# A change to a kernel

A Trainium2 kernel in raw Bass. Each change is traced through the code before it is run; then its result is given, and at the end why.

## The inputs

From the reference program:

~~~python
kernel_name = 'mk_adj_resnorm_d2_adj_512_899bd4'
~~~

The reference program's inputs, by name, type and shape:

~~~text
x: float32 [32, 512, 512]
adj: float32 [512, 512]
L0_gnn_weight: float32 [512, 512]
L0_gnn_bias: float32 [512]
L1_gnn_w_qkv: float32 [512, 1536]
L1_gnn_w_proj: float32 [512, 512]
L1_gnn_b_proj: float32 [512]
L1_gnn_ln_gamma: float32 [512]
L1_gnn_ln_beta: float32 [512]
~~~

## The kernel

This version passes the check below. Parts that the changes do not touch are left out, as marked.

~~~python
from contextlib import ExitStack
import concourse.bass as bass
from concourse import mybir
F32 = mybir.dt.float32
F32R = mybir.dt.float32r
BF16 = mybir.dt.bfloat16
ALU = mybir.AluOpType
ACT = mybir.ActivationFunctionType
P = 128
EPS = 1e-5
MASKED = -1.0e30
def graph_layers(nc, x, adj, w0, b0, wqkv, wproj, bproj, gamma, beta, out):
    B, N, D = x.shape
    T = N // P
    HEAD = 64
    PAIRS = D // (2 * HEAD)
# ... lines 17 to 21 left out
    def rows(m):
        return m.rearrange("(t p) d -> p t d", p=P)
    def f32(ap):
        return ap.bitcast(F32)
    with ExitStack() as whole:
        def keep(name, shape, dt):
            return whole.enter_context(nc.sbuf_tensor(name, shape, dt))
        w_hi = keep("w_hi", [P, 4, T, D], F32R)
        w_lo = keep("w_lo", [P, 4, T, D], F32R)
        mask_bias = keep("mask_bias", [P, T, N], BF16)
        bproj_row = keep("bproj_row", [P, D], F32)
        gamma_row = keep("gamma_row", [P, D], F32)
        ident = whole.enter_context(nc.sbuf_tensor("ident", [P, P], F32, side="right"))
# ... lines 35 to 39 left out
        psum = [whole.enter_context(nc.psum_tensor(f"bank{i}", [P, 512], F32)) for i in range(8)]
        def load_u_turned(sp, b):
            for j in range(T):
                cols = slice(j * P, (j + 1) * P)
                sp.dma_start(f32(xt_hi[:, :, cols]), uth_dram[b, j]).then_inc(xt_loaded, 16)
                sp.dma_start(f32(xt_lo[:, :, cols]), utl_dram[b, j]).then_inc(xt_loaded, 16)
        with ExitStack() as first:
            def sb(name, shape, dt):
                return first.enter_context(nc.sbuf_tensor(name, shape, dt))
            def sem(name):
                return whole.enter_context(nc.semaphore(name))
# ... lines 51 to 86 left out
            with nc.Block() as block:
                @block.sync
                def _(sp):
                    sp.dma_start(adj_in[:], rows(adj)).then_inc(adj_loaded, 16)
                    sp.dma_start(x_in[:], rows(x[0])).then_inc(x_loaded, 16)
                    sp.dma_start(w0_in[:], rows(w0)).then_inc(w0_loaded, 16)
# ... lines 93 to 98 left out
                def _(pool):
                    pool.memset(half_neg[:], -0.5)
                    pool.memset(ident[:], 0.0).then_inc(ident_made, 1)
# ... lines 102 to 114 left out
                def _(act):
                    for m in range(T):
                        act.wait_ge(adj_turned, m + 1)
                        act.activation(adjt_hi[:, m, :], psum[m][:], ACT.Copy).then_inc(adjt_hi_made, 1)
                @block.vector
                def _(dve):
                    dve.wait_ge(adj_loaded, 16)
                    dve.tensor_scalar(mask_bias[:], adj_in[:], 0.0, MASKED, ALU.is_equal, ALU.mult)
                    for m in range(T):
                        dve.wait_ge(adjt_hi_made, m + 1)
                        dve.tensor_tensor(adjt_lo[:, m, :], psum[m][:], f32(adjt_hi[:, m, :]), ALU.subtract)\
# ... lines 126 to 149 left out
            yz_bank = psum[0:4]
            turn_bank = psum[4:6]
            block = whole.enter_context(nc.Block())
            @block.sync
            def _(sp):
                def store_ut(b, j):
                    cols = slice(j * P, (j + 1) * P)
                    sp.wait_ge(utlo_made, b * 4 + (j + 1))
                    sp.dma_start(uth_dram[b, j], f32(ut_hi[:, :, cols])).then_inc(ut_stored[j], 16)
                    sp.dma_start(utl_dram[b, j], f32(ut_lo[:, :, cols])).then_inc(ut_stored[j], 16)
                def store_ub(b):
                    sp.wait_ge(ub_made, b * 4 + 4)
                    sp.dma_start(rows(ub_dram[b]), ub[:]).then_inc(ub_stored, 16)
                def load_x(b):
                    sp.wait_ge(xb_made, b * 4)
                    sp.dma_start(x_in[:], rows(x[b])).then_inc(x_loaded, 16)
                def more_w(first):
                    for g in range(first, first + T):
                        sp.wait_ge(wlo_made, g - 3)
                        load_w(sp, g)
                def batch(b, first=False, last=False):
                    if not last:
                        load_x(b + 1)
                    if not first:
# ... lines 174 to 176 left out
                    if isinstance(b, int) and b < 2:
# ... lines 178 to 185 left out
                    if isinstance(b, int) and b == 0:
                        more_w(8)
                batch(0, first=True)
# ... lines 189 to 199 left out
            def _(pool):
                def add_beta(b, j, first):
                    pool.wait_ge(u_made, b * 4 + (j + 1))
                    if j == 0 and not first:
                        pool.wait_ge(ub_stored, b * 16)
                    pool.tensor_tensor(ub[:, j, :], u[:, j, :], beta_row[:], ALU.add).then_inc(ub_made, 1)
                def add_b0(b, j):
                    pool.wait_ge(xlo_made, b * 4 + (j + 1))
                    if not (isinstance(b, int) and b == 0):
                        pool.wait_ge(res_made, b * 4 + (j - 3))
                    pool.tensor_tensor(xb[:, j, :], x_in[:, j, :], b0_row[:], ALU.add).then_inc(xb_made, 1)
                def batch(b, first=False, last=False):
# ... lines 212 to 217 left out
                    for j in range(T):
                        add_beta(b, j, first)
# ... lines 220 to 223 left out
                batch(0, first=True)
# ... lines 225 to 228 left out
            def _(pe):
                def y(b, j, first=False):
                    bank = yz_bank[j]
                    if not first:
                        pe.wait_ge(res_made, b * 4 + (j - 3))
                    n = 0
                    for a, c in ((x_hi, adjt_hi), (x_hi, adjt_lo), (x_lo, adjt_hi)):
                        if j == 0 and c is adjt_hi:
                            pe.wait_ge(xhi_made if a is x_hi else xlo_made, b * 4 + 4)
# ... lines 238 to 242 left out
                def z(b, j):
                    bank = yz_bank[j]
                    if isinstance(b, int) and b == 0 and j == 0:
                        pe.wait_ge(w0lo_made, T)
                    for m in range(T):
                        if j == 0:
                            pe.wait_ge(ylo_made, b * 4 + (m + 1))
                        for i, (a, c) in enumerate(((yt_hi, w0_hi), (yt_hi, w0_lo), (yt_lo, w0_hi))):
# ... lines 251 to 253 left out
                def turn(b, j, free=True):
                    pe.wait_ge(u_made, b * 4 + (j + 1))
                    if free:
                        pe.wait_ge(utlo_made, b * 4 + (j - 1))
                    for d in range(T):
                        last = pe.transpose(turn_bank[j % 2][:, d * P:(d + 1) * P], u[:, j, d * P:(d + 1) * P],
                                            ident[:])
                    last.then_inc(u_turned, 1)
                def batch(b, first=False):
                    y(b, 0, first)
                    if not first:
                        turn(b - 1, 2)
                    y(b, 1, first)
                    if not first:
                        turn(b - 1, 3)
                    y(b, 2, first)
                    y(b, 3, first)
# ... lines 271 to 273 left out
                    turn(b, 0, free=not first)
                    z(b, 3)
                    turn(b, 1, free=not first)
                batch(0, first=True)
                with pe.Fori(1, B, 1) as b:
                    batch(b)
            def last_turn(pe, j):
                pe.wait_ge(u_made, (B - 1) * 4 + (j + 1))
                pe.wait_ge(utlo_made, (B - 1) * 4 + (j - 1))
                for d in range(T):
                    last = pe.transpose(turn_bank[j % 2][:, d * P:(d + 1) * P], u[:, j, d * P:(d + 1) * P],
                                        ident[:])
                last.then_inc(u_turned, 1)
            @block.scalar
            def _(act):
                def x_hi_part(b):
                    act.wait_ge(x_loaded, b * 16 + 16)
                    for m in range(T):
                        act.activation(x_hi[:, m, :], x_in[:, m, :], ACT.Copy).then_inc(xhi_made, 1)
                def y_hi_part(b, j):
                    act.wait_ge(yz_done, b * 8 + (j + 1))
                    act.activation(yt_hi[:, j, :], yz_bank[j][:], ACT.Copy).then_inc(yhi_made, 1)
# ... lines 296 to 299 left out
                def ut_hi_part(b, j):
                    act.wait_ge(u_turned, b * 4 + (j + 1))
                    if not (isinstance(b, int) and b == 0):
                        act.wait_ge(ut_stored[j], b * 32)
                    act.activation(ut_hi[:, :, j * P:(j + 1) * P],
                                   turn_bank[j % 2][:].rearrange("p (d n) -> p d n", d=T), ACT.Copy)\
                        .then_inc(uthi_made, 1)
                def w0_hi_part():
                    act.wait_ge(w0_loaded, 16)
                    for m in range(T):
                        act.activation(w0_hi[:, m, :], w0_in[:, m, :], ACT.Copy).then_inc(w0hi_made, 1)
                def w_hi_part(b, g):
                    if isinstance(b, int) and b < 2:
                        g += 8 * b
                        act.wait_ge(w_loaded[g % T], 16 * (g // T + 1))
                        act.activation(w_hi[:, g // T, g % T, :], w_in[:, g % T, :], ACT.Copy)\
                            .then_inc(whi_made, 1)
                def batch(b, first=False, last=False):
                    for j in range(T):
                        y_hi_part(b, j)
                        w_hi_part(b, j)
                        if not first and j < 2:
# ... lines 322 to 324 left out
                    if not first:
# ... lines 326 to 339 left out
                batch(0, first=True)
# ... lines 341 to 347 left out
            def _(dve):
                def x_lo_part(b, m):
                    dve.wait_ge(xhi_made, b * 4 + (m + 1))
                    dve.tensor_tensor(x_lo[:, m, :], x_in[:, m, :], f32(x_hi[:, m, :]), ALU.subtract)\
                        .then_inc(xlo_made, 1)
                def y_lo_part(b, j):
                    dve.wait_ge(yhi_made, b * 4 + (j + 1))
                    dve.tensor_tensor(yt_lo[:, j, :], yz_bank[j][:], f32(yt_hi[:, j, :]), ALU.subtract)\
                        .then_inc(ylo_made, 1)
                def row_stats(b, j, free=True):
# ... lines 358 to 361 left out
                    dve.tensor_tensor(res[:, j % 2, :], yz_bank[j][:], xb[:, j, :], ALU.add)\
# ... lines 363 to 369 left out
                    dve.tensor_scalar(var_eps[:, j:j + 1], mean_var[:, j, 1:2], EPS, None, ALU.add)\
# ... lines 371 to 375 left out
                def ut_lo_part(b, j):
                    dve.wait_ge(uthi_made, b * 4 + (j + 1))
                    cols = slice(j * P, (j + 1) * P)
                    dve.tensor_tensor(ut_lo[:, :, cols], turn_bank[j % 2][:].rearrange("p (d n) -> p d n", d=T),
                                      f32(ut_hi[:, :, cols]), ALU.subtract).then_inc(utlo_made, 1)
                def w0_lo_part():
                    for m in range(T):
                        dve.wait_ge(w0hi_made, m + 1)
                        dve.tensor_tensor(w0_lo[:, m, :], w0_in[:, m, :], f32(w0_hi[:, m, :]), ALU.subtract)\
                            .then_inc(w0lo_made, 1)
                def w_lo_part(b, g):
                    if isinstance(b, int) and b < 2:
                        g += 8 * b
                        dve.wait_ge(whi_made, g + 1)
                        dve.tensor_tensor(w_lo[:, g // T, g % T, :], w_in[:, g % T, :],
                                          f32(w_hi[:, g // T, g % T, :]), ALU.subtract).then_inc(wlo_made, 1)
                def batch(b, first=False, last=False):
                    for j in range(T):
                        y_lo_part(b, j)
                        w_lo_part(b, j)
                        if not first and j < 2:
# ... lines 397 to 400 left out
                    row_stats(b, 0, free=not first)
# ... lines 402 to 404 left out
                    row_stats(b, 1, free=not first)
# ... lines 406 to 421 left out
                batch(0, first=True)
# ... lines 423 to 428 left out
        with ExitStack() as second:
            def sb(name, shape, dt):
                return second.enter_context(nc.sbuf_tensor(name, shape, dt))
            def sem(name):
                return second.enter_context(nc.semaphore(name))
            q_hi = sb("q_hi", [P, PAIRS, N], F32R)
            q_lo = sb("q_lo", [P, PAIRS, N], F32R)
            k_hi = sb("k_hi", [P, PAIRS, N], F32R)
            k_lo = sb("k_lo", [P, PAIRS, N], F32R)
            v = sb("v", [P, T, 2 * PAIRS, 2, HEAD], F32R)
            probs = sb("probs", [P, 2, 2, N], F32)
            pt_hi = sb("pt_hi", [P, 2, T, N], F32R)
            pt_lo = sb("pt_lo", [P, 2, T, N], F32R)
            ot_hi = sb("ot_hi", [P, PAIRS, N], F32R)
            ot_lo = sb("ot_lo", [P, PAIRS, N], F32R)
# ... lines 444 to 447 left out
            bias_row = sb("bias_row", [P, 4, 2], F32)
            sums = sb("sums", [P, 4, 2], F32)
            inv_sums = sb("inv_sums", [P, 4, 2], F32)
            stats = sb("o_stats", [P, T, 2, 6], F32)
            mean_var = sb("o_mean_var", [P, T, 2, 2], F32)
# ... lines 453 to 464 stand in the diff
            inv_made = sem("inv_made")
            probs_made = sem("probs_made")
            probs_turned = sem("probs_turned")
            pthi_made = sem("pthi_made")
            ptlo_made = sem("ptlo_made")
            pv_done = sem("pv_done")
            ot_half = sem("ot_half")
            ot_summed = sem("ot_summed")
            othi_made = sem("othi_made")
            otlo_made = sem("otlo_made")
            qk_done = sem("qk_done")
            qkhi_made = sem("qkhi_made")
            qklo_made = sem("qklo_made")
            v_done = sem("v_done")
            vhi_made = sem("vhi_made")
            vlo_made = sem("vlo_made")
            proj_done = sem("proj_done")
            o_made = sem("o_made")
# ... lines 483 to 489 left out
            gamma_done = sem("gamma_done")
            t_made = sem("t_made")
            o_added = sem("o_added")
            u_loaded = sem("u_loaded")
            last_u_loaded = sem("last_u_loaded")
# ... lines 495 to 507 stand in the diff
                return o[:, n, :], ub[:]
            def row_at(k, steps):
                return steps.index(k) if k in steps else None
            def output_at(b, k, j):
                if j == 1 and k == 5:
                    return None
                if k % T == j or (j == 1 and k == 7):
                    return (b - 1, PAIRS - 1) if k < T else (b, k // T - 1)
                return None
            @block.sync
            def _(sp):
                def load_xt(b):
                    sp.wait_ge(v_done, b * 4)
# ... lines 521 to 525 left out
                def finish(b, last=False):
# ... lines 527 to 530 left out
                    for n in range(0 if last else T - 1, T):
                        sp.wait_ge(y_made, b * 4 + (n - 3))
                        if not last and not (isinstance(b, int) and b == B - 1):
# ... lines 534 to 541 left out
                sp.wait_ge(v_done, B * 4)
# ... lines 543 to 548 left out
            def _(pool):
                def normalise(b, k):
                    pool.wait_ge(inv_made, b * STEPS + (k + 1))
                    strip, rest = slice(0, STRIP), slice(STRIP, N)
                    pool.tensor_tensor(probs[:, k % 2, 0, strip], probs[:, k % 2, 0, strip],
                                       inv_sums[:, k % 4, 0:1].to_broadcast((P, STRIP)), ALU.mult)
                    for a, cols in ((0, rest), (1, slice(0, N))):
                        pool.tensor_scalar(probs[:, k % 2, a, cols], probs[:, k % 2, a, cols],
                                           inv_sums[:, k % 4, a:a + 1], 0.0, ALU.mult, ALU.add)\
                            .then_inc(probs_made, 1)
# ... lines 559 to 562 left out
                def add_ub(n):
# ... lines 564 to 566 left out
                    pool.tensor_tensor(t_row, t_row, ub_row, ALU.add).then_inc(u_added, 1)
                def scale_and_add(b, n):
                    pool.wait_ge(z_made, b * 4 + (n - 3))
                    pool.tensor_tensor(t[:], t[:], gamma_row[:], ALU.mult).then_inc(gamma_done, 1)
                    pool.wait_ge(u_loaded, b * 64 + 16 * (n - 3))
                    pool.tensor_tensor(o[:, n, :], o[:, n, :], ub[:], ALU.add).then_inc(ub_added, 1)
                def add_z(b, n):
                    pool.wait_ge(gamma_done, b * 4 + (n - 3))
                    pool.wait_ge(ub_added, b * 4 + (n - 3))
# ... lines 576 to 587 stand in the diff
                            power(b, row_at(k, O_STEP), 0)
                normalise(0, 0)
                batch(0, last_part=False)
                with pool.Fori(1, B - 1, 1) as b:
                    batch(b)
                batch(B - 1, more=False)
# ... lines 594 to 600 left out
            @block.tensor
            def _(pe):
                def scores(b, k):
                    pair, n = k // T % PAIRS, k % T
# ... lines 605 to 725 stand in the diff
                batch(B - 1, more=False)
                project(B, 0, 48)
            @block.scalar
            def _(act):
                def exponent(b, k):
                    for a in range(2):
                        act.wait_ge(max_found, b * 32 + (2 * k + a + 1))
                        act.activation(probs[:, k % 2, a, :], probs[:, k % 2, a, :], ACT.Exp,
# ... lines 734 to 759 stand in the diff
                    if p == 0 and not (isinstance(b, int) and b == 0):
                        act.wait_ge(proj_done, b * 4)
                    act.activation(ot_hi[:, p, :], ot[:], ACT.Copy).then_inc(othi_made, 1)
                def scaled(b, n):
                    act.wait_ge(shift_made[0], b * 4 + (n - 3))
                    if not (isinstance(b, int) and b == 1 and n == 0):
# ... lines 766 to 772 left out
                def unit_hi(b, k, i, more):
                    if k // T == 0:
                        v_hi_part(b, i)
                    elif k // T >= 2 and more:
                        qk_hi_part(b + 1, (k // T - 2) * 4 + i)
# ... lines 778 to 787 stand in the diff
                            scaled(b, row_at(k, Z_STEP))
                        if output_at(b, k, 1) and (last_part or k >= T):
# ... lines 790 to 801 stand in the diff
                    qk_hi_part(0, i)
                for j in range(T):
                    act.wait_ge(l0_ut_stored[j], 32 * B)
                batch(0, last_part=False)
                with act.Fori(1, B - 1, 1) as b:
                    batch(b)
                batch(B - 1, more=False)
                ot_halves(B - 1, PAIRS - 1)
                ot_hi_part(B - 1, PAIRS - 1)
                for n in range(T):
                    result(B, n)
            @block.vector
            def _(dve):
                def masked_max(b, k, waited=False):
# ... lines 816 to 847 stand in the diff
                    dve.wait_ge(othi_made, b * 4 + (p + 1))
                    dve.tensor_tensor(ot_lo[:, p, :], ot[:], f32(ot_hi[:, p, :]), ALU.subtract)\
                        .then_inc(otlo_made, 1)
                def statistics(b, n, i, rows_of):
# ... lines 852 to 856 left out
                    dve.tensor_scalar(var_eps[:, n, i:i + 1], mean_var[:, n, i, 1:2], EPS, None, ALU.add)\
                        .then_inc(eps_added[i], 1)
                def row_shift(b, n, i):
                    dve.wait_ge(rstd_made[i], b * 4 + (n - 3))
# ... lines 861 to 870 stand in the diff
                def add_layernorm(n):
                    t_row = rows_of(B, n)[0]
                    dve.scalar_tensor_tensor(out=t_row, in0=o[:, n, :], scalar=mean_var[:, n, 0, 0:1],
                                             in1=gamma_row[:], op0=ALU.subtract, op1=ALU.mult)\
                        .then_inc(t_made, 1)
                    dve.wait_ge(rstd_made[0], B * 4 + (n - 3))
                    dve.wait_ge(t_made, n + 1)
                    dve.scalar_tensor_tensor(out=t_row, in0=t_row, scalar=rstd[:, n, 0:1], in1=o[:, n, :],
                                             op0=ALU.mult, op1=ALU.add).then_inc(o_added, 1)
# ... lines 880 to 923 stand in the diff
                for i in range(4, 2 * PAIRS):
                    qk_lo_part(0, i)
                dve.wait_ge(l0_ub_stored, 16 * B)
                batch(0, last_part=False)
# ... lines 928 to 930 left out
                batch(B - 1, more=False)
                ot_sum(B - 1, PAIRS - 1)
                ot_lo_part(B - 1, PAIRS - 1)
                for i in range(T + 3):
                    if i < T:
                        add_bproj(B, i)
# ... lines 937 to 961 left out
~~~

## The check

Each version is built for the chip and then run in the instruction-level simulator with its race detector on. The run must end, and the outputs must be finite and agree with the reference within bounds. A version can fail by a data race, a semaphore race, a deadlock, NaN or inf, wrong values, a read of memory that it has not written, or a refusal by the build. The simulator fills memory that was never written with NaN and refuses most reads of bytes that still belong to an earlier tile.

## Change 1, to the kernel above

~~~diff
--- before.py
+++ after.py
@@ -453,12 +453,17 @@
             var_eps = sb("o_var_eps", [P, T, 2], F32)
             rstd = sb("o_rstd", [P, T, 2], F32)
             shift = sb("o_shift", [P, T, 2], F32)
-            s_bank, t_bank, g_bank = (psum[0:2], psum[2:4]), psum[4:6], psum[6:8]
-            o_bank = g_bank
+            s_bank, t_bank, o_bank = psum[0:2], psum[2:4], psum[4:6]
+            g_bank = psum[6:8] + o_bank
+            TOP, BOTTOM = slice(0, HEAD), slice(HEAD, P)
             STEPS = PAIRS * T
             STRIP = 32
             l0_res_made, l0_utlo_made, l0_ub_made = res_made, utlo_made, ub_made
             l0_ub_stored, l0_ut_stored = ub_stored, ut_stored
+            v_half = sem("v_half")
+            proj_half = sem("proj_half")
+            qk_half = sem("qk_half")
+            pv_half = sem("pv_half")
             scores_made = sem("scores_made")
             max_found = sem("max_found")
             exp_made = sem("exp_made")
@@ -495,13 +500,19 @@
             u_added = sem("u_added")
             y_made = sem("y_made")
             y_stored = sem("y_stored")
-            O_STEP = [4, 5, 6, 7]
-            Z_STEP = [5, 7, 9, 11]
-            S_STEP = [8, 11, 12, 13]
-            FILL = [20, 12, 16, 0]
-            BEFORE = [sum(FILL[:n]) for n in range(T)]
-            assert sum(FILL) == 48
-            assert S_STEP[-1] + 2 < STEPS
+            O_STEP = [6, 7, 9, 11]
+            Z_STEP = [7, 9, 11, 12]
+            S_STEP = [9, 11, 13, 14]
+            FILL = [(4, 10), (5, 9), (5, 7)]
+            EARLY = (4, 2, 2)
+            BEFORE = [sum(EARLY) + sum(sum(f) for f in FILL[:n]) for n in range(T - 1)]
+            assert sum(EARLY) + sum(sum(f) for f in FILL) == 48
+            assert S_STEP[-1] + 1 < STEPS
+            def turned(i):
+                return t_bank[i][:].rearrange("p (a m n) -> p a m n", a=2, m=T)
+            def turned_into(rows, k, i):
+                first = k % T * P + i * HEAD
+                return rows[:, :, :, first:first + HEAD]
             def rows_of(b, n):
                 if isinstance(b, int) and b == B:
                     return probs[:, n // 2, n % 2, :], f32(xt_lo[:, n, :])
@@ -576,12 +587,12 @@
                     pool.tensor_tensor(o[:, n, :], o[:, n, :], t[:], ALU.add).then_inc(u_added, 1)
                 def batch(b, last_part=True, more=True):
                     for k in range(STEPS):
+                        if last_part and row_at(k - 1, Z_STEP) is not None:
+                            add_z(b, row_at(k - 1, Z_STEP))
                         if last_part and row_at(k - 1, S_STEP) is not None:
                             power(b, row_at(k - 1, S_STEP), 1)
                         if k + 1 < STEPS or more:
                             normalise(b, k + 1)
-                        if last_part and row_at(k - 1, Z_STEP) is not None:
-                            add_z(b, row_at(k - 1, Z_STEP))
                         if last_part and row_at(k, Z_STEP) is not None:
                             scale_and_add(b, row_at(k, Z_STEP))
                         if last_part and row_at(k, O_STEP) is not None:
@@ -605,121 +616,183 @@
                     if n == 0:
                         pe.wait_ge(qklo_made, (b + k // STEPS) * 8 + (2 * pair + 2))
                     parts = ((q_hi, k_hi), (q_hi, k_lo), (q_lo, k_hi))
-                    for a in range(2):
-                        if not (isinstance(b, int) and b * STEPS + k < 2):
-                            pe.wait_ge(max_found, b * 32 + (2 * k + a - 3))
+                    if not (isinstance(b, int) and b * STEPS + k == 0):
+                        pe.wait_ge(max_found, b * 32 + 2 * k)
                     for i, (l, r) in enumerate(parts):
                         for a in range(2):
                             h = slice(a * HEAD, (a + 1) * HEAD)
-                            last = pe.matmul(s_bank[k % 2][a][:], l[h, pair, n * P:(n + 1) * P], r[h, pair, :],
+                            last = pe.matmul(s_bank[a][:], l[h, pair, n * P:(n + 1) * P], r[h, pair, :],
                                              start=i == 0, stop=i == 2)
                             if i == 2:
                                 last.then_inc(scores_made, 1)
-                def turn(b, k):
+                def ready_to_turn(b, k):
+                    pe.wait_ge(probs_made, b * 32 + (2 * k + 2))
+                    if not (isinstance(b, int) and b * STEPS + k == 0):
+                        pe.wait_ge(ptlo_made, b * 32 + 2 * k)
+                def turn(k):
                     for a in range(2):
-                        pe.wait_ge(probs_made, b * 32 + (2 * k + a + 1))
-                        if not (isinstance(b, int) and b * STEPS + k == 0):
-                            pe.wait_ge(ptlo_made, b * 32 + (2 * k + a - 1))
                         for m in range(T):
-                            last = pe.transpose(t_bank[a][:, m * P:(m + 1) * P],
-                                                probs[:, k % 2, a, m * P:(m + 1) * P], ident[:])
-                        last.then_inc(probs_turned, 1)
-                def attend_v(b, p, last_part, more):
-                    for a in range(2):
-                        pe.wait_ge(pthi_made, b * 32 + (8 * p + 7 + a))
-                        if p == 0:
-                            if a == 0:
-                                pe.wait_ge(vlo_made, b * 4 + 4)
-                        elif p == 1 and last_part:
-                            pe.wait_ge(o_made, b * 4 + (a - 1))
-                        elif p >= 2 and more:
-                            pe.wait_ge(qklo_made, b * 8 + (4 * (p - 2) + a + 11))
-                        else:
-                            pe.wait_ge(ot_summed, b * 8 + (2 * p + a - 1))
-                        for part in (pt_hi, pt_lo):
-                            if part is pt_lo:
-                                pe.wait_ge(ptlo_made, b * 32 + (8 * p + 7 + a))
-                            for m in range(T):
-                                w = v[:, m, 2 * p + a, :, :].rearrange("p s d -> p (s d)")
-                                last = pe.matmul(o_bank[a][:], w, part[:, a, m, :],
-                                                 start=part is pt_hi and m == 0, stop=part is pt_lo and m == T - 1)
-                        last.then_inc(pv_done, 1)
-                def qk_matmuls(b, first, count, begin=False):
+                            for i, h in enumerate((TOP, BOTTOM)):
+                                cols = slice((a * T + m) * HEAD, (a * T + m + 1) * HEAD)
+                                last = pe.transpose(t_bank[i][:, cols], probs[h, k % 2, a, m * P:(m + 1) * P],
+                                                    ident[h, h])
+                                if a == 1 and m == T - 1:
+                                    last.then_inc(probs_turned, 1)
+                def attend_v(b, p, run):
+                    if run == 1:
+                        pe.wait_ge(pv_half, b * 8 + (2 * p + 2))
+                    for part in (pt_hi, pt_lo):
+                        if run == 0:
+                            pe.wait_ge(pthi_made if part is pt_hi else ptlo_made, b * 32 + (8 * p + 8))
+                        for m in range(T):
+                            first, end = part is pt_hi and m == 0, part is pt_lo and m == T - 1
+                            if run == 1 and end:
+                                if p < PAIRS - 1:
+                                    ready_to_turn(b, 4 * p + 4)
+                                elif not (isinstance(b, int) and b == B - 1):
+                                    ready_to_turn(b + 1, 0)
+                            for a, h in ((run, TOP), (1 - run, BOTTOM)):
+                                w = v[h, m, 2 * p + a, :, :].rearrange("p s d -> p (s d)")
+                                last = pe.matmul(o_bank[a][:], w, part[h, a, m, :], start=run == 0 and first,
+                                                 stop=run == 1 and end)
+                                if end:
+                                    last.then_inc(pv_done if run else pv_half, 1)
+                def half_pair(banks, left, right, run, first, end):
+                    top = pe.matmul(banks[run][:], left[run][TOP], right[run][TOP], start=run == 0 and first,
+                                    stop=run == 1 and end)
+                    bottom = pe.matmul(banks[1 - run][:], left[1 - run][BOTTOM], right[1 - run][BOTTOM],
+                                       start=run == 0 and first, stop=run == 1 and end)
+                    return top, bottom
+                def qk_matmuls(b, first, count):
+                    begin = isinstance(b, int) and b == 0
                     for g in range(first, first + count):
-                        i, (m, s) = g // 12, divmod(g % 12, 3)
+                        i, run, (m, s) = g // 24 * 2, g // 12 % 2, divmod(g % 12, 3)
                         if g == 0:
                             pe.wait_ge(xt_loaded, b * 128 + 128)
-                        if g % 12 == 0:
-                            if i % 4 >= 2 or (begin and i >= 2):
-                                pe.wait_ge(qklo_made, b * 8 + (i - 1))
-                            elif not begin:
-                                pe.wait_ge(ot_summed, b * 8 + (i // 4 * 2 + i % 4 - 5))
-                        pair, w = i // 2, i % 2
+                        if g % 24 == 0:
+                            if begin:
+                                if i == 2:
+                                    pe.wait_ge(l0_utlo_made, 4 * B)
+                                elif i >= 4:
+                                    pe.wait_ge(qklo_made, i - 2)
+                            elif i == 0:
+                                if isinstance(b, int) and b == 1:
+                                    pe.wait_ge(vlo_made, 2)
+                                else:
+                                    pe.wait_ge(o_made, b * 4 - 6)
+                            elif i == 4:
+                                pe.wait_ge(qklo_made, b * 8 + 2)
+                            else:
+                                pe.wait_ge(ot_summed, b * 8 + (i // 2 - 5))
+                        elif g % 12 == 0:
+                            pe.wait_ge(qk_half, b * 8 + (i + 2))
                         a, c = ((w_hi, xt_hi), (w_hi, xt_lo), (w_lo, xt_hi))[s]
-                        last = pe.matmul(g_bank[i % 2][:], a[:, w, m, pair * P:(pair + 1) * P], c[:, m, :],
-                                         start=g % 12 == 0, stop=g % 12 == 11)
+                        pair = i // 2
+                        pieces = half_pair([g_bank[i % 4], g_bank[i % 4 + 1]],
+                                           [a[:, w, m, pair * P:(pair + 1) * P] for w in range(2)], [c[:, m, :]] * 2,
+                                           run, g % 12 == 0, g % 12 == 11)
                         if g % 12 == 11:
-                            last.then_inc(qk_done, 1)
+                            for piece in pieces:
+                                piece.then_inc(qk_done if run else qk_half, 1)
                 def v_matmuls(b, first, count):
                     for g in range(first, first + count):
-                        n, (m, s) = g // 12, divmod(g % 12, 3)
-                        if g % 12 == 0:
-                            if n >= 2:
-                                pe.wait_ge(vlo_made, b * 4 + (n - 1))
-                            elif isinstance(b, int) and b == 0:
-                                pe.wait_ge(qklo_made, 7 + n)
+                        n, run, (m, s) = g // 24 * 2, g // 12 % 2, divmod(g % 12, 3)
+                        if g % 24 == 0:
+                            if isinstance(b, int) and b == 0:
+                                pe.wait_ge(qklo_made, 6 + n)
+                            elif n == 0:
+                                pe.wait_ge(qklo_made, b * 8 + 6)
                             else:
-                                pe.wait_ge(ot_summed, b * 8 + (n - 1))
+                                pe.wait_ge(ot_summed, b * 8)
+                        elif g % 12 == 0:
+                            pe.wait_ge(v_half, b * 4 + (n + 2))
                         a, c = ((xt_hi, w_hi), (xt_hi, w_lo), (xt_lo, w_hi))[s]
-                        last = pe.matmul(g_bank[n % 2][:], a[:, m, n * P:(n + 1) * P], c[:, 2, m, :],
-                                         start=g % 12 == 0, stop=g % 12 == 11)
+                        pieces = half_pair([g_bank[n], g_bank[n + 1]],
+                                           [a[:, m, (n + w) * P:(n + w + 1) * P] for w in range(2)],
+                                           [c[:, 2, m, :]] * 2, run, g % 12 == 0, g % 12 == 11)
                         if g % 12 == 11:
-                            last.then_inc(v_done, 1)
+                            for piece in pieces:
+                                piece.then_inc(v_done if run else v_half, 1)
                 def project(b, first, count):
                     for g in range(first, first + count):
-                        n, (p, s) = g // 12, divmod(g % 12, 3)
-                        if g % 12 == 0:
-                            if n >= 2:
-                                pe.wait_ge(o_made, b * 4 + (n - 5))
-                            elif isinstance(b, int) and b == B:
-                                pe.wait_ge(ot_summed, b * 8 + (n - 1))
-                            else:
-                                pe.wait_ge(ot_summed, b * 8 + (n + 1))
-                        if n == 0 and s == 0 and p >= PAIRS - 2:
-                            pe.wait_ge(otlo_made, b * 4 + (p - 3))
+                        n, run, (p, s) = g // 24 * 2, g // 12 % 2, divmod(g % 12, 3)
+                        if g % 24 == 0:
+                            if n == 0:
+                                pe.wait_ge(otlo_made, b * 4)
+                                if not (isinstance(b, int) and b == B):
+                                    pe.wait_ge(vlo_made, b * 4 + 2)
+                            elif not (isinstance(b, int) and b == B):
+                                pe.wait_ge(ot_summed, b * 8 + 2)
+                        elif g % 12 == 0:
+                            pe.wait_ge(proj_half, b * 4 + (n - 2))
                         a, c = ((ot_hi, w_hi), (ot_hi, w_lo), (ot_lo, w_hi))[s]
-                        last = pe.matmul(g_bank[n % 2][:], a[:, p, n * P:(n + 1) * P], c[:, 3, p, :],
-                                         start=g % 12 == 0, stop=g % 12 == 11)
+                        pieces = half_pair([g_bank[n], g_bank[n + 1]],
+                                           [a[:, p, (n + w) * P:(n + w + 1) * P] for w in range(2)],
+                                           [c[:, 3, p, :]] * 2, run, g % 12 == 0, g % 12 == 11)
                         if g % 12 == 11:
-                            last.then_inc(proj_done, 1)
+                            for piece in pieces:
+                                piece.then_inc(proj_done if run else proj_half, 1)
                 def batch(b, last_part=True, more=True):
-                    for k in range(STEPS):
-                        turn(b, k)
-                        if k % 2:
-                            for ahead in (k + 2, k + 3):
-                                if ahead < STEPS or more:
-                                    scores(b, ahead)
-                        group, part = divmod(k, T)
+                    def fill(group, first, count):
                         if group == 0:
-                            v_matmuls(b, BEFORE[part], FILL[part])
+                            v_matmuls(b, first, count)
                         elif group == 1 and last_part:
-                            project(b, BEFORE[part], FILL[part])
+                            project(b, first, count)
+                        elif 2 <= group < PAIRS and more:
+                            qk_matmuls(b + 1, 48 * (group - 2) + first, count)
+                        elif group == PAIRS and more:
+                            v_matmuls(b + 1, first, count)
+                    def step(k, group, part):
+                        filled = group == 0 or (last_part if group == 1 else more)
+                        begin, (front, back) = BEFORE[part], FILL[part]
+                        turn(k)
+                        fill(group, begin, front)
+                        if k + 2 < STEPS or more:
+                            scores(b, k + 2)
+                        if part < T - 2:
+                            if filled:
+                                fill(group, begin + front, back - 1)
+                            ready_to_turn(b, k + 1)
+                            if filled:
+                                fill(group, begin + front + back - 1, 1)
+                        else:
+                            fill(group, begin + front, back)
+                            fill(group + 1, 0, EARLY[0] - 1)
+                            ready_to_turn(b, k + 1)
+                            fill(group + 1, EARLY[0] - 1, 1)
+                    def last_step(k, group):
+                        turn(k)
+                        if k + 2 < STEPS or more:
+                            scores(b, k + 2)
+                        fill(group + 1, EARLY[0], EARLY[1])
+                        if group == 0:
+                            pe.wait_ge(vlo_made, b * 4 + 4)
+                        elif group == 1 and last_part:
+                            pe.wait_ge(o_made, b * 4)
                         elif group >= 2 and more:
-                            qk_matmuls(b + 1, 48 * (group - 2) + BEFORE[part], FILL[part])
-                        if part == T - 1:
-                            attend_v(b, group, last_part, more)
-                qk_matmuls(0, 0, 12, begin=True)
+                            pe.wait_ge(qklo_made, b * 8 + (4 * group + 4))
+                        else:
+                            pe.wait_ge(ot_summed, b * 8 + 2 * group)
+                        attend_v(b, group, 0)
+                        fill(group + 1, EARLY[0] + EARLY[1], EARLY[2])
+                        attend_v(b, group, 1)
+                    for group in range(PAIRS):
+                        for part in range(T - 1):
+                            step(T * group + part, group, part)
+                        last_step(T * group + T - 1, group)
+                qk_matmuls(0, 0, 12)
                 last_turn(pe, 2)
-                qk_matmuls(0, 12, 12, begin=True)
+                qk_matmuls(0, 12, 12)
                 last_turn(pe, 3)
-                qk_matmuls(0, 24, 12, begin=True)
+                qk_matmuls(0, 24, 12)
                 pe.wait_ge(l0_res_made, 4 * B)
                 scores(0, 0)
+                qk_matmuls(0, 36, 24)
                 scores(0, 1)
-                qk_matmuls(0, 36, 24, begin=True)
-                scores(0, 2)
-                qk_matmuls(0, 60, 36, begin=True)
-                pe.wait_ge(l0_utlo_made, 4 * B)
+                qk_matmuls(0, 60, 36)
+                v_matmuls(0, 0, sum(EARLY) - 1)
+                ready_to_turn(0, 0)
+                v_matmuls(0, sum(EARLY) - 1, 1)
                 batch(0, last_part=False)
                 with pe.Fori(1, B - 1, 1) as b:
                     batch(b)
@@ -734,26 +807,22 @@
                                        bias=bias_row[:, k % 4, a:a + 1], scale=-1.0,
                                        accum_out=sums[:, k % 4, a:a + 1]).then_inc(exp_made, 1)
                 def pt_hi_part(b, k):
-                    n = k % T
-                    for a in range(2):
-                        act.wait_ge(probs_turned, b * 32 + (2 * k + a + 1))
-                        act.activation(pt_hi[:, a, :, n * P:(n + 1) * P],
-                                       t_bank[a][:].rearrange("p (m n) -> p m n", m=T), ACT.Copy)\
-                            .then_inc(pthi_made, 1)
+                    act.wait_ge(probs_turned, b * 32 + (2 * k + 2))
+                    for i in range(2):
+                        act.activation(turned_into(pt_hi, k, i), turned(i), ACT.Copy).then_inc(pthi_made, 1)
                 def qk_hi_part(b, i):
-                    act.wait_ge(qk_done, b * 8 + (i + 1))
-                    act.activation((q_hi, k_hi)[i % 2][:, i // 2, :], g_bank[i % 2][:], ACT.Copy)\
+                    act.wait_ge(qk_done, b * 8 + (i // 2 * 2 + 2))
+                    act.activation((q_hi, k_hi)[i % 2][:, i // 2, :], g_bank[i % 4][:], ACT.Copy)\
                         .then_inc(qkhi_made, 1)
                 def v_hi_part(b, n):
-                    act.wait_ge(v_done, b * 4 + (n + 1))
-                    act.activation(v[:, n, :, 0, :], g_bank[n % 2][:].rearrange("p (h d) -> p h d", d=HEAD),
+                    act.wait_ge(v_done, b * 4 + (n // 2 * 2 + 2))
+                    act.activation(v[:, n, :, 0, :], g_bank[n][:].rearrange("p (h d) -> p h d", d=HEAD),
                                    ACT.Copy).then_inc(vhi_made, 1)
                 def ot_halves(b, p):
-                    act.wait_ge(pv_done, b * 8 + (2 * p + 1))
+                    act.wait_ge(pv_done, b * 8 + (2 * p + 2))
                     if not (isinstance(b, int) and b * PAIRS + p == 0):
                         act.wait_ge(otlo_made, b * 4 + p)
                     act.activation(ot[0:HEAD, :], o_bank[0][HEAD:P, :], ACT.Copy).then_inc(ot_half, 1)
-                    act.wait_ge(pv_done, b * 8 + (2 * p + 2))
                     act.activation(ot[HEAD:P, :], o_bank[1][0:HEAD, :], ACT.Copy).then_inc(ot_half, 1)
                 def ot_hi_part(b, p):
                     act.wait_ge(ot_summed, b * 8 + (2 * p + 2))
@@ -778,10 +847,14 @@
                 def batch(b, last_part=True, more=True):
                     for k in range(STEPS):
                         if k % T == 3:
+                            unit_hi(b, k, 2, more)
                             unit_hi(b, k, 3, more)
+                        pt_hi_part(b, k)
                         if output_at(b, k, 0) and (last_part or k >= T):
                             ot_halves(*output_at(b, k, 0))
-                        pt_hi_part(b, k)
+                        if k % T == 1:
+                            unit_hi(b, k, 0, more)
+                            unit_hi(b, k, 1, more)
                         if last_part and row_at(k - 1, S_STEP) is not None:
                             result(b, row_at(k - 1, S_STEP))
                         if last_part and row_at(k, Z_STEP) is not None:
@@ -790,12 +863,11 @@
                             ot_hi_part(*output_at(b, k, 1))
                         if k + 2 < STEPS or more:
                             exponent(b, k + 2)
-                        if k % T < 3:
-                            unit_hi(b, k, k % T, more)
-                for i in range(3):
+                for i in range(2):
                     qk_hi_part(0, i)
                 act.wait_ge(l0_ub_made, 4 * B)
                 exponent(0, 0)
+                qk_hi_part(0, 2)
                 qk_hi_part(0, 3)
                 exponent(0, 1)
                 for i in range(4, 2 * PAIRS):
@@ -816,32 +888,35 @@
                     if not waited:
                         dve.wait_ge(scores_made, b * 32 + (2 * k + 2))
                     for a in range(2):
-                        dve.tensor_tensor_reduce(probs[:, k % 2, a, :], s_bank[k % 2][a][:], mask_bias[:, k % T, :],
+                        dve.tensor_tensor_reduce(probs[:, k % 2, a, :], s_bank[a][:], mask_bias[:, k % T, :],
                                                  -SCALE, 3.0e38, ALU.add, ALU.min,
                                                  bias_row[:, k % 4, a:a + 1]).then_inc(max_found, 1)
                 def inverse(b, k):
                     dve.wait_ge(exp_made, b * 32 + (2 * k + 2))
                     dve.reciprocal(inv_sums[:, k % 4, :], sums[:, k % 4, :]).then_inc(inv_made, 1)
+                def scores_at(b, k):
+                    dve.wait_ge(scores_made, b * 32 + (2 * k + 2))
                 def pt_lo_part(b, k, scores_too):
-                    cols = slice(k % T * P, (k % T + 1) * P)
-                    for a in range(2):
-                        dve.wait_ge(pthi_made, b * 32 + (2 * k + a + 1))
-                        if a == 1 and scores_too:
-                            dve.wait_ge(scores_made, b * 32 + (2 * k + 6))
-                        dve.tensor_tensor(pt_lo[:, a, :, cols], t_bank[a][:].rearrange("p (m n) -> p m n", m=T),
-                                          f32(pt_hi[:, a, :, cols]), ALU.subtract).then_inc(ptlo_made, 1)
+                    for i in range(2):
+                        dve.wait_ge(pthi_made, b * 32 + (2 * k + i + 1))
+                        if i == 1 and scores_too:
+                            scores_at(b, k + 2)
+                        dve.tensor_tensor(turned_into(pt_lo, k, i), turned(i), f32(turned_into(pt_hi, k, i)),
+                                          ALU.subtract).then_inc(ptlo_made, 1)
                 def qk_lo_part(b, i):
                     dve.wait_ge(qkhi_made, b * 8 + (i + 1))
                     hi, lo = ((q_hi, q_lo), (k_hi, k_lo))[i % 2]
-                    dve.tensor_tensor(lo[:, i // 2, :], g_bank[i % 2][:], f32(hi[:, i // 2, :]), ALU.subtract)\
+                    dve.tensor_tensor(lo[:, i // 2, :], g_bank[i % 4][:], f32(hi[:, i // 2, :]), ALU.subtract)\
                         .then_inc(qklo_made, 1)
                 def v_lo_part(b, n):
                     dve.wait_ge(vhi_made, b * 4 + (n + 1))
-                    dve.tensor_tensor(v[:, n, :, 1, :], g_bank[n % 2][:].rearrange("p (h d) -> p h d", d=HEAD),
+                    dve.tensor_tensor(v[:, n, :, 1, :], g_bank[n][:].rearrange("p (h d) -> p h d", d=HEAD),
                                       f32(v[:, n, :, 0, :]), ALU.subtract).then_inc(vlo_made, 1)
-                def ot_sum(b, p):
+                def ot_sum(b, p, scores_of=None):
                     for a in range(2):
                         dve.wait_ge(ot_half, b * 8 + (2 * p + a + 1))
+                        if a == 1 and scores_of:
+                            scores_at(*scores_of)
                         h = slice(a * HEAD, (a + 1) * HEAD)
                         dve.tensor_tensor(ot[h, :], o_bank[a][h, :], ot[h, :], ALU.add).then_inc(ot_summed, 1)
                 def ot_lo_part(b, p):
@@ -861,10 +936,10 @@
                     dve.tensor_scalar(shift[:, n, i:i + 1], mean_var[:, n, i, 0:1], rstd[:, n, i:i + 1], -1.0,
                                       ALU.mult, ALU.mult).then_inc(shift_made[i], 1)
                 def add_bproj(b, n):
-                    dve.wait_ge(proj_done, b * 4 + (n - 3))
+                    dve.wait_ge(proj_done, b * 4 + (n // 2 * 2 - 2))
                     if n == 0 and not (isinstance(b, int) and b == 1):
                         dve.wait_ge(y_stored, b * 64 - 64)
-                    dve.tensor_tensor(o[:, n, :], g_bank[n % 2][:], bproj_row[:], ALU.add).then_inc(o_made, 1)
+                    dve.tensor_tensor(o[:, n, :], g_bank[n][:], bproj_row[:], ALU.add).then_inc(o_made, 1)
                 def first_statistics(b, n):
                     dve.wait_ge(o_made, b * 4 + (n - 3))
                     statistics(b, n, 0, o[:, n, :])
@@ -880,44 +955,42 @@
                 def last_statistics(b, n):
                     dve.wait_ge(u_added, b * 4 + (n - 3))
                     statistics(b, n, 1, rows_of(b, n)[0])
-                def unit_lo(b, k, i, more):
+                def unit_lo(b, k, i, last_part, more):
                     if k // T == 0:
                         v_lo_part(b, i)
+                    elif k // T == 1 and last_part:
+                        add_bproj(b, i)
                     elif k // T >= 2 and more:
                         qk_lo_part(b + 1, (k // T - 2) * 4 + i)
                 def batch(b, last_part=True, more=True):
                     for k in range(STEPS):
+                        group, part = divmod(k, T)
                         ahead = k + 2 < STEPS or more
-                        if output_at(b, k, 0) and (last_part or k >= T):
-                            ot_sum(*output_at(b, k, 0))
-                        if k % T in (1, 2):
-                            unit_lo(b, k, k % T - 1, more)
-                        elif k % T == 3:
-                            unit_lo(b, k, 3, more)
-                        if last_part and k == O_STEP[3]:
-                            add_bproj(b, 3)
+                        summed = output_at(b, k, 0) and (last_part or k >= T)
                         if k + 1 < STEPS or more:
                             inverse(b, k + 1)
-                        pt_lo_part(b, k, ahead)
+                        if part >= 2:
+                            unit_lo(b, k, part * 2 - 4, last_part, more)
+                            unit_lo(b, k, part * 2 - 3, last_part, more)
+                        pt_lo_part(b, k, ahead and part != 0)
                         if last_part and row_at(k - 1, S_STEP) is not None:
                             row_shift(b, row_at(k - 1, S_STEP), 1)
                         if last_part and row_at(k, Z_STEP) is not None:
                             row_shift(b, row_at(k, Z_STEP), 0)
+                        if summed:
+                            ot_sum(*output_at(b, k, 0), scores_of=(b, k + 2) if ahead else None)
                         if ahead:
-                            masked_max(b, k + 2, waited=True)
+                            masked_max(b, k + 2, waited=part != 0 or summed)
                         if output_at(b, k, 1) and (last_part or k >= T):
                             ot_lo_part(*output_at(b, k, 1))
                         if last_part and row_at(k, O_STEP) is not None:
-                            if k != O_STEP[3]:
-                                add_bproj(b, row_at(k, O_STEP))
                             first_statistics(b, row_at(k, O_STEP))
                         if last_part and row_at(k, S_STEP) is not None:
                             last_statistics(b, row_at(k, S_STEP))
-                        if k % T == 2:
-                            unit_lo(b, k, 2, more)
-                for i in range(3):
+                for i in range(2):
                     qk_lo_part(0, i)
                 masked_max(0, 0)
+                qk_lo_part(0, 2)
                 qk_lo_part(0, 3)
                 masked_max(0, 1)
                 inverse(0, 0)
~~~

### Trace

1. The diff, in order.
- Banks: scores psum[0:2], turns psum[2:4], o_bank psum[4:6], g_bank = psum 6, 7, 4, 5. Four `*_half` semaphores are new.
- New O/Z/S steps, FILL, EARLY, BEFORE, and the helpers `turned` and `turned_into`.
- Pool: `add_z` moves ahead of `power` and `normalise`.
- PE: scores in one bank pair; transposes, P·V, qk, v and proj split into 64-row halves; matmuls rescheduled.
- ACT and DVE: copies in pairs, new order of units, waits in `scores_at`.

2. Half products. `half_pair` in run 0 sends TOP of left[0] to banks[0] and BOTTOM of left[1] to banks[1]; run 1 swaps them. Each bank gets 12 TOP and 12 BOTTOM products, so the K sum is complete, and `start=run == 0 and first` opens each bank once. Can two row tiles meet in one bank? The Trainium skill's PSUM page says different row tiles must not access one bank at the same time. At the run change PE waits: `qk_half, b * 8 + (i + 2)` (i=0: 2, i=6: 8), `v_half, b * 4 + (n + 2)` (2, 4), `proj_half, b * 4 + (n - 2)` (b=1: 2, 4). Each run 0 posts two increments. `pv_half, b * 8 + (2 * p + 2)` does the same for P·V. No meeting remains.

3. Turns. TOP writes only t_bank[0], BOTTOM only t_bank[1]. Columns are (a*4+m)*64, the last ending at 512, one bank. `ident[h, h]` is 64x64 on the same partitions as its input. `turned_into` starts at k%4*128 + i*64, which matches the query rows of half i. Two increments come per k, and ACT waits 2k+2. Bank reuse waits for `ptlo_made, b * 32 + 2 * k`, which is all of step k-1. The subtraction has three free dims on its SBUF side (a, m, n), within the three 3-D patterns named for tensor_tensor.

4. Does pt_hi of the next group overwrite what P·V still reads? ACT's `pt_hi_part` waits for probs_turned of k=4p+4; those transposes are issued after `attend_v(b, group, 1)`, and the skill's TensorE page says matmuls complete in program order. The write is ordered behind the reads.

5. Scores. `max_found, b * 32 + 2 * k` equals masked_max through k-1, so banks 0 and 1 have been read. probs[k%2] is rewritten by masked_max(k+2) after pt_lo_part(k) on DVE, which follows probs_turned(k). At part 0 `scores_too` is false; then either `ot_sum(..., scores_of=...)` waits, or `waited` is false and masked_max waits itself. Batch 0, k=0 has summed false, so it does wait.

6. Fill counts. BEFORE = 8, 22, 36. Part 0 issues 8-11 and 12-21; part 1 22-26 and 27-35; part 2 36-40 and 41-47; EARLY supplies 0-7. All 48 occur once. The prologue issues v 0-6 and 7, and qk 0-95 as 12+12+12+24+36.

7. Bank 6, 7 reuse. project 0 (PE k=2) waits vlo_made b*4+2; qk i=0 (k=6) waits o_made b*4-2 in the form `b * 4 - 6` with b+1, or vlo_made 2 for batch 1; qk i=4 (k=10) waits qklo_made 2 of that batch; v n=0 (k=14) waits qklo 6, meaning i=4, 5 have been read. Each threshold covers the two readers.

8. Bank 4, 5 reuse. v n=2 (k=1) waits ot_summed b*8; project n=2 (k=5) b*8+2; qk i=2 (k=9) with b+1 gives b*8+4; i=6 (k=13) b*8+6. DVE does those sums at k=0, 4, 8, 12. Before P·V PE waits for vlo 4, o_made b*4, qklo b*8+12 and b*8+16. ot_summed implies ACT's earlier reads through ot_half.

9. Is there a cycle over groups? Group 0: v g=23 at PE k=1 feeds ACT `unit_hi` at k=1 after pt_hi(1), then DVE unit_lo at k=2, then PE's project 0 late in k=2. v g=47 at k=2 feeds ACT and DVE at k=3, before `vlo_made, b * 4 + 4`. Middle group: add_bproj 0, 1 at DVE k=6 need proj g=23 (PE k=5); 2, 3 at k=7 need g=47 (k=6). PE waits for o_made only after turn(7) and scores(9). Groups 2 and 3 repeat the first shape. All edges point back.

10. ready_to_turn before the last P·V pair needs probs_made for k+1. Pool does normalise(k+1) at its step k after power(k-1), and that needs DVE last_statistics of step k-1. For n=0..3 add_z falls at pool k=8, 10, 12, 13, and the statistics at DVE k=9, 11, 13, 14: earlier in every case. Z at 11 and 12 share `t`: pool does add_z(2) at the top of k=12, and it needs only gamma_done and ub_added from pool k=11, so ACT's wait for it at k=12 is served. power(3) at k=15 follows statistics at 14.

11. Output halves. ot_hi_part(b,0) at ACT k=7 waits proj_done b*4, done at PE k=6. ot_halves for p=1 waits otlo p=0, done at DVE k=7; k=8 follows. At k=1, otlo reaches b*4 before project 0 at k=2.

12. Prologue. scores(0,0) follows `l0_res_made, 4 * B`, which frees psum 0-3, so t_bank is freed too. qk i=2 enters psum 4, 5, the former turn banks, after `l0_utlo_made, 4 * B`, which follows both last_turns in PE order. g=48 waits qklo 2, which DVE makes before masked_max(0,0); g=72 waits qklo 4, made after masked_max(0,0) but before masked_max(0,1), while scores(0,1) is already issued. No cycle. q_hi and k_hi are first written after qk g=23, no earlier than before relative to last_turn(2).

13. q/k overwrite: pair 3 of batch b+1 is copied after g=95 at PE k=14, while scores(b,15) are issued at k=13. v of b+1 is written after v_done at g=23, behind P·V of batch b. Both close by PE order.

14. Tail. project(B) waits otlo_made 4B, which frees psum 4, 5; psum 6, 7 were freed by o_made (B-1)*4. add_bproj(B,n) waits proj_done 4B-2, then 4B. It closes.

15. qk(b+1) now wants xt at k=6 rather than k=8. `load_xt` waits v_done, complete at k=2; the order of load_xt against finish on the sync queue is left out, so only that remains open.

16. No fault was found. The riskiest new access is qk or project in psum 4, 5, shared with P·V; the lines `pe.wait_ge(ot_summed, b * 8 + (i // 2 - 5))` and `pe.wait_ge(ot_summed, b * 8 + 2)` close it. The residual risk is a hang through the unseen sync queue or an operand rule. The forecast is a pass.

Verdict before the run: it passes the check (chance of passing: 77 in 100).

### Result

The version passed the check. It also gave the right result on a Trainium2 chip.

## Why change 1 passed

A near version deadlocked:

~~~text
DeadlockException: Deadlock detected!
simulate(): machine quiescent with 68 timeline(s) still parked — deadlock:
  core 0 I-1477: parked on SemWait { wait: SyncWait { sync_type: semaphore, id: 147, ant_name: Some("inv_made"), wait_mode: sem_ge_imm, wait_value: Some(16), wait_reg: None }, receive_overhead_ns: 35 }
  core 0 I-2715: parked on SemWait { wait: SyncWait { sync_type: semaphore, id: 154, ant_name: Some("ot_summed"), wait_mode: sem_ge_imm, wait_value: Some(8), wait_reg: None }, receive_overhead_ns: 29 }
[cut]
~~~

From that version to this one:

~~~diff
--- before.py
+++ after.py
@@ -684,5 +684,5 @@
                                 pe.wait_ge(qklo_made, b * 8 + 2)
                             else:
-                                pe.wait_ge(ot_summed, b * 8 + (i - 6))
+                                pe.wait_ge(ot_summed, b * 8 + (i // 2 - 5))
                         elif g % 12 == 0:
                             pe.wait_ge(qk_half, b * 8 + (i + 2))
~~~

The tightest place is psum[4:6], which P·V now shares with the second pair of each qk, v and project cycle. For the qk work of the next batch, i=6 uses `g_bank[2]` and `g_bank[3]`, that is psum 4 and 5. Their last reader is `ot_sum` of p=2, done by DVE at k=12. The line `pe.wait_ge(ot_summed, b * 8 + (i // 2 - 5))` asks for 8 - 2 = 6 when b=1, exactly the sums of p=0, 1 and 2.

The near version had `(i - 6)`. At i=2 both forms give -4, but at i=6 it asked for 8, which includes the sums of p=3. PE reaches that wait at g=72 in k=13, in the front part of FILL (22 to 26), before `scores(b, k + 2)` for k=15. P·V of p=3 is issued only at k=15, so PE waited on its own later work.

The message fits: a wait for `ot_summed` 8 (I-2715, likely this PE wait), and `inv_made` 16 (I-1477, likely `normalise(0, 15)`), whose scores were never issued. The rule comes from the code: PE may not wait for a count fed by matmuls later in its own program.

The trace in hindsight. The forecast was right. Step 8 decided it: it gave i=6 the threshold b*8+6 at k=13 and placed the sums at DVE k=0, 4, 8 and 12, so the count is reached at k=12, before P·V of p=3. Step 16 named the access to psum 4, 5 as the riskiest and cited that same line as closing it. Step 9 passed over group 3 with "repeat the first shape", so only step 8 evaluates this wait.

One sentence of step 9 is false: PE does not wait for o_made only after turn(7) and scores(9), because from batch 1 on qk i=0 of the next batch already waits for it at k=6, as step 7 says. That wait asks only for add_bproj 0 and 1, which DVE does at k=6 from proj g=23 of PE k=5, so the conclusion of step 9 stands.

Step 15 left the order of the sync queue open because its lines are left out. The passing run settles that doubt for the simulator, and the right result on a Trainium2 chip was also reported. The operand-rule doubt of step 16 is settled for the build too.

To carry over. When matmul groups are rescheduled and share PSUM banks with a later product, evaluate each bank-reuse threshold at every index that reaches it, and check that its count needs only work issued earlier on the waiting engine; a formula that fits i=2 can be too high at i=6.
